# A change to a kernel

A Trainium2 kernel in Tile. Each change is traced through the code before it is run; then its result is given, and at the end why.

## The inputs

The reference program's inputs, by name, type and shape:

~~~text
x: float32 [4, 256, 56, 56]
L0_conv_w1: float32 [32, 256]
L0_conv_b1: float32 [32]
L0_conv_w2: float32 [32, 256]
L0_conv_b2: float32 [32]
L0_conv_w3: float32 [256, 256]
L0_conv_b3: float32 [256]
L0_conv_wp: float32 [2, 2]
L0_conv_bp: float32 [2]
L0_conv_bn1_g: float32 [34]
L0_conv_bn1_b: float32 [34]
L0_conv_bn1_m: float32 [34]
L0_conv_bn1_v: float32 [34]
L0_conv_cw1: float32 [32, 34]
L0_conv_bn2_g: float32 [32]
L0_conv_bn2_b: float32 [32]
L0_conv_bn2_m: float32 [32]
L0_conv_bn2_v: float32 [32]
L0_conv_cw2: float32 [32, 32]
L0_conv_cb2: float32 [32]
L1_attn_qkv_w: float32 [768, 256]
L1_attn_qkv_b: float32 [768]
L1_attn_proj_w: float32 [256, 256]
L1_attn_proj_b: float32 [256]
L1_ffn_attention_mask: float32 [8, 1, 1, 4096]
L1_ffn_wr: float32 [256, 1]
L1_ffn_br: float32 [1]
L1_ffn_w1: float32 [256, 1024]
L1_ffn_b1: float32 [1024]
L1_ffn_w2: float32 [1024, 256]
L1_ffn_b2: float32 [256]
~~~

## The kernel

This version passes the check below. Parts that the changes do not touch are left out, as marked.

~~~python
from contextlib import ExitStack
import concourse.bass as bass
import concourse.tile as tile
from concourse import mybir
from concourse._compat import with_exitstack
F32 = mybir.dt.float32
BF16 = mybir.dt.bfloat16
AF = mybir.ActivationFunctionType
ALU = mybir.AluOpType
AX = mybir.AxisListType
PSUM = bass.MemoryType.PSUM
DRAM = bass.MemoryType.DRAM
P = 128
NB = 4
C = 256
H = W = 56
HW = H * W
KS = 7
PAD = 3
KK = KS * KS
WP = W + 2 * PAD
REL = 32
SH = 8
BN_EPS = GN_EPS = 1e-5
LN_EPS = 1e-5
NH = 8
DH = 32
SCALE = DH**-0.5
CSHIFT = 5.0
FF = 4 * C
TOPK = int(0.5 * HW) - 1
CH = 8 * W
NCH = HW // CH
NT = (HW + P - 1) // P
COLS = (
# ... lines 36 to 41 left out
COL = {name: i for i, name in enumerate(COLS)}
def view(t, offset, dims):
    return bass.AP(t.tensor, t.offset + offset, [list(t.ap[0])] + [list(d) for d in dims])
def bn_affine(nc, pool, par, n, eps, tag):
    s = pool.tile([n, 1], F32, tag=f"{tag}s", name=f"{tag}s")
    nc.scalar.activation(s, par[:, 3:4], AF.Sqrt, bias=eps)
    nc.vector.reciprocal(s, s)
    nc.vector.tensor_tensor(s, s, par[:, 0:1], ALU.mult)
    t = pool.tile([n, 1], F32, tag=f"{tag}t", name=f"{tag}t")
    nc.vector.tensor_tensor(t, s, par[:, 2:3], ALU.mult)
    nc.vector.tensor_tensor(t, par[:, 1:2], t, ALU.subtract)
    return s, t
@with_exitstack
def conv_layer(ctx: ExitStack, tc: tile.TileContext, d, xs: bass.AP):
    nc = tc.nc
    x = d["x"]
    const = ctx.enter_context(tc.tile_pool(name="conv_const", bufs=1))
    dram = ctx.enter_context(tc.tile_pool(name="conv_dram", bufs=1, space=DRAM))
    x3d = dram.tile([P, SH, H, WP], F32, name="x3d")
    ppd = dram.tile([2, WP, WP], F32, name="ppd")
    posd = dram.tile([2, KK, HW], F32, name="posd")
    par = const.tile([P, len(COLS)], F32, name="par")
    nc.sync.dma_start(par, d["par"])
    pposs = const.tile([2 * KK, 4], F32, name="pposs")
    nc.scalar.dma_start(pposs, d["par_pos"])
    ident = const.tile([P, P], F32, name="ident")
    nc.scalar.dma_start(ident, d["ident"])
    gavg = const.tile([P, P], F32, name="gavg")
    nc.scalar.dma_start(gavg, d["gavg"])
    w12 = const.tile([P, 2, 2, REL], F32, name="w12")
    nc.scalar.dma_start(w12[:, 0], d["w1T"].rearrange("(c p) o -> p c o", p=P))
    nc.scalar.dma_start(w12[:, 1], d["w2T"].rearrange("(c p) o -> p c o", p=P))
    w3 = const.tile([P, 2, C], F32, name="w3")
    nc.scalar.dma_start(w3, d["w3T"].rearrange("(c p) o -> p c o", p=P))
    cw1 = const.tile([P, P], F32, name="cw1")
    nc.scalar.dma_start(cw1, d["cw1_diag"])
    cw1p = const.tile([2, P], F32, name="cw1p")
    nc.scalar.dma_start(cw1p, d["cw1_pos"])
    cw2 = const.tile([P, P], F32, name="cw2")
    nc.scalar.dma_start(cw2, d["cw2_diag"])
    eps = const.tile([P, 1], F32, name="eps")
    nc.vector.memset(eps, GN_EPS)
    col = lambda name: par[:, COL[name] : COL[name] + 1]
    a1 = const.tile([P, HW], F32, name="a1")
    a2 = const.tile([P, WP, WP], F32, name="a2")
    with ExitStack() as pre:
        xp = pre.enter_context(tc.tile_pool(name="x", bufs=NB))
        sp = pre.enter_context(tc.tile_pool(name="pre_small", bufs=2))
        stp = pre.enter_context(tc.tile_pool(name="stag", bufs=2))
        ps = pre.enter_context(tc.tile_pool(name="pre_psum", bufs=4, space=PSUM))
        pss = pre.enter_context(tc.tile_pool(name="pre_psum_small", bufs=2, space=PSUM))
        xn = []
        for n in range(NB):
            t = xp.tile([P, 2, HW], F32, tag="x", name=f"x{n}")
# ... lines 96 to 101 left out
        sh1 = const.tile([P, 1], F32, name="sh1")
        nc.vector.tensor_scalar(sh1, s1, col("b1"), t1, ALU.mult, ALU.add)
        sh2 = const.tile([P, 1], F32, name="sh2")
        nc.vector.tensor_scalar(sh2, s1, col("b2"), None, ALU.mult)
        with tc.tile_pool(name="pos", bufs=1) as pp:
            wp = pp.tile([2, 2], F32, name="wp")
            nc.sync.dma_start(wp, d["wpT"])
            bp = pp.tile([2, 1], F32, name="bp")
            nc.sync.dma_start(bp, d["bp"])
            ppf = ppd.rearrange("j h w -> j (h w)")
            for i in range(0, WP * WP, CH):
                n = min(CH, WP * WP - i)
                loc = pp.tile([2, CH], F32, tag="loc", name=f"loc{i}", bufs=3)
                nc.sync.dma_start(loc[:, :n], d["loc"][:, i : i + n])
                pst = pss.tile([P, CH], F32, tag="small", name=f"pst{i}")
                nc.tensor.matmul(pst[:2, :n], wp, loc[:, :n], start=True, stop=True)
                pt = pp.tile([2, CH], F32, tag="pt", name=f"pt{i}", bufs=3)
                nc.scalar.activation(pt[:, :n], pst[:2, :n], AF.Identity, bias=bp)
                nc.sync.dma_start(ppf[:, i : i + n], pt[:, :n])
            cen = pp.tile([2 * KK, H, W], F32, name="cen")
            shf = pp.tile([2 * KK, H, W], F32, name="shf")
# ... lines 123 to 140 left out
        for n in range(NB):
            mv = sp.tile([P, 2, 2], F32, tag="mv", name=f"mv{n}")
            for c in range(2):
                st = sp.tile([P, NCH, 6], F32, tag="st", name=f"st{n}_{c}")
# ... lines 145 to 147 left out
            pm = pss.tile([P, CH], F32, tag="small", name=f"pm{n}")
            nc.tensor.matmul(pm[:, 0:2], gavg, mv[:, :, 0], start=True, stop=True)
            gm = sp.tile([P, 2], F32, tag="gm", name=f"gm{n}")
            nc.vector.tensor_copy(gm, pm[:, 0:2])
            dv = sp.tile([P, 2], F32, tag="dv", name=f"dv{n}")
# ... lines 153 to 155 left out
            pv = pss.tile([P, CH], F32, tag="small", name=f"pv{n}")
            nc.tensor.matmul(pv[:, 0:2], gavg, dv, start=True, stop=True)
            rs = sp.tile([P, 2], F32, tag="rs", name=f"rs{n}")
# ... lines 159 to 165 left out
        for q in range(NCH):
            f = slice(q * CH, (q + 1) * CH)
            for i in range(2):
                pt = ps.tile([P, 512], F32, tag="ps", name=f"px{i}_{q}")
# ... lines 170 to 183 left out
            stag = stp.tile([P, NB * 2, 8, WP], F32, tag="stag", name=f"stag{q}")
            for n in range(NB):
                for g in range(2):
                    pt = ps.tile([P, 512], F32, tag="ps", name=f"p3_{q}_{n}_{g}")
# ... lines 188 to 216 left out
    RB = 4
    RS = 2
    FS = RS * W
    KF = KS * FS
    x_nat = x.rearrange("n (l s) f -> (n l) s f", s=SH)
    xs_nat = xs.rearrange("n (l s) f -> (n l) s f", s=SH)
    x3p = ctx.enter_context(tc.tile_pool(name="x3", bufs=2))
    xrp = ctx.enter_context(tc.tile_pool(name="xr", bufs=2))
    lp = ctx.enter_context(tc.tile_pool(name="logits", bufs=2))
    yp = ctx.enter_context(tc.tile_pool(name="y", bufs=2))
    prp = ctx.enter_context(tc.tile_pool(name="prod", bufs=4))
    smp = ctx.enter_context(tc.tile_pool(name="soft", bufs=2))
    mm = ctx.enter_context(tc.tile_pool(name="mm", bufs=2, space=PSUM))
    accp = ctx.enter_context(tc.tile_pool(name="acc", bufs=2, space=PSUM))
    for b in range(H // RB):
        r0 = b * RB
        x3 = x3p.tile([P, SH, RB + 2 * PAD, WP], F32, tag="x3", name=f"x3_{b}")
        lo, hi = max(r0 - PAD, 0), min(r0 + RB + PAD, H)
# ... lines 235 to 238 left out
        xr = xrp.tile([P, SH, RB * W], F32, tag="xr", name=f"xr_{b}")
        nc.sync.dma_start(xr, x_nat[:, :, r0 * W : (r0 + RB) * W])
        for s in range(RB // RS):
            rr = r0 + s * RS
            at = f"{b}_{s}"
            lg = lp.tile([P, KK, FS], F32, tag="lg", name=f"lg_{at}")
            lgf = lg.rearrange("p k f -> p (k f)")
            pos = lp.tile([2, KK, FS], F32, tag="pos", name=f"pos_{at}")
            nc.sync.dma_start(pos, posd[:, :, rr * W : rr * W + FS])
            posf = pos.rearrange("j k f -> j (k f)")
            for ki in range(KS):
                y1 = yp.tile([P, KF], F32, tag="y1", name=f"y1_{at}_{ki}")
# ... lines 251 to 257 left out
                p1 = mm.tile([P, 2, 512], F32, tag="mm", name=f"p1_{at}_{ki}")
# ... lines 259 to 264 left out
                y2 = yp.tile([P, KF], F32, tag="y2", name=f"y2_{at}_{ki}")
# ... lines 266 to 269 left out
                p2 = mm.tile([P, 2, 512], F32, tag="mm", name=f"p2_{at}_{ki}")
# ... lines 271 to 278 left out
            mx = smp.tile([P, FS], F32, tag="mx", name=f"mx_{at}")
# ... lines 280 to 282 left out
            rz = smp.tile([P, FS], F32, tag="rz", name=f"rz_{at}")
            nc.vector.tensor_reduce(rz, lg.rearrange("p k f -> p f k"), AX.X, ALU.add)
            nc.vector.reciprocal(rz, rz)
            acc = accp.tile([P, 2, 512], F32, tag="acc", name=f"acc_{at}")
            for k in range(KK):
                ki, kj = divmod(k, KS)
                pr = prp.tile([P, SH * FS], F32, tag="pr", name=f"pr_{at}_{k}")
                nc.vector.tensor_tensor(
                    pr.rearrange("p (s h w) -> p s h w", s=SH, h=RS),
                    x3[:, :, s * RS + ki : s * RS + ki + RS, kj : kj + W],
                    view(lg, k * FS, [[0, SH], [W, RS], [1, W]]),
                    ALU.mult,
                )
                for g in range(2):
                    nc.tensor.matmul(
                        acc[:, g, : 4 * FS], ident, pr[:, g * 4 * FS : (g + 1) * 4 * FS],
                        start=k == 0, stop=k == KK - 1,
                    )
            at_s = slice(s * FS, (s + 1) * FS)
            o = smp.tile([P, SH, FS], F32, tag="o", name=f"o_{at}")
            for g in range(2):
                nc.vector.tensor_tensor(
                    o[:, 4 * g : 4 * g + 4],
                    acc[:, g, : 4 * FS].rearrange("p (s f) -> p s f", s=4),
                    view(rz, 0, [[0, 4], [1, FS]]),
                    ALU.mult,
                )
            nc.gpsimd.tensor_tensor(xr[:, :, at_s], xr[:, :, at_s], o, ALU.add)
        nc.scalar.dma_start(xs_nat[:, :, r0 * W : (r0 + RB) * W], xr)
def layer_norm(nc, ps, pool, mean_w, eps, src, dst, n, width, at):
    p = ps.tile([P, 2, 512], F32, tag="mm", name=f"ln_p_{at}")
    for c in range(2):
        nc.tensor.matmul(p[:, 0, :n], mean_w, src[:, c], start=c == 0, stop=c == 1)
    xc = pool.tile([P, 2, width], F32, tag="ln_xc", name=f"ln_xc_{at}")
    nc.vector.tensor_tensor(
        xc[:, :, :n], src, p[:, 0:1, :n].to_broadcast([P, 2, n]), ALU.subtract
    )
    nc.scalar.activation(dst, xc[:, :, :n], AF.Square)
    for c in range(2):
        nc.tensor.matmul(p[:, 1, :n], mean_w, dst[:, c], start=c == 0, stop=c == 1)
    rs = pool.tile([P, 1, width], F32, tag="ln_rs", name=f"ln_rs_{at}")
    nc.scalar.activation(rs[:, 0, :n], p[:, 1, :n], AF.Sqrt, bias=eps)
    nc.vector.reciprocal(rs[:, 0, :n], rs[:, 0, :n])
    nc.vector.tensor_tensor(
        dst, xc[:, :, :n], rs[:, :, :n].to_broadcast([P, 2, n]), ALU.mult
    )
@with_exitstack
def attn_layer(ctx: ExitStack, tc: tile.TileContext, d, xs: bass.AP, ts: bass.AP):
    nc = tc.nc
    const = ctx.enter_context(tc.tile_pool(name="attn_const", bufs=1))
    tp = ctx.enter_context(tc.tile_pool(name="t", bufs=2))
    qkp = ctx.enter_context(tc.tile_pool(name="qk", bufs=1))
    lnp = ctx.enter_context(tc.tile_pool(name="attn_ln", bufs=2))
    wkp = ctx.enter_context(tc.tile_pool(name="wk", bufs=3))
    outp = ctx.enter_context(tc.tile_pool(name="attn_out", bufs=2))
    mm = ctx.enter_context(tc.tile_pool(name="attn_mm", bufs=2, space=PSUM))
    accp = ctx.enter_context(tc.tile_pool(name="attn_acc", bufs=4, space=PSUM))
    par = const.tile([P, len(COLS)], F32, name="apar")
    nc.sync.dma_start(par, d["par"])
    col = lambda name: par[:, COL[name] : COL[name] + 1]
    wqkv = const.tile([P, 2, 3 * C], F32, name="wqkv")
    nc.sync.dma_start(wqkv, d["qkv_wT"].rearrange("(c p) o -> p c o", p=P))
    wo = const.tile([P, 2, C], F32, name="wo")
    nc.sync.dma_start(wo, d["proj_wT"].rearrange("(c p) o -> p c o", p=P))
    vb = const.tile([P, C], F32, name="vb")
    nc.sync.dma_start(vb, d["v_b"].to_broadcast([P, C]))
    mean_w = const.tile([P, P], F32, name="amean")
    nc.vector.memset(mean_w, 1.0 / C)
    eps = const.tile([P, 1], F32, name="aeps")
    nc.vector.memset(eps, LN_EPS)
    five = const.tile([P, 1], F32, name="five")
    nc.vector.memset(five, CSHIFT)
    QB = 512
    for b in range(NB):
        t = tp.tile([P, 2, HW], F32, tag="t", name=f"t{b}")
        for q in range(0, HW, QB):
            n = min(QB, HW - q)
            nc.sync.dma_start(
                t[:, :, q : q + n], xs[b, :, q : q + n].rearrange("(c p) f -> p c f", p=P)
            )
        qk = [qkp.tile([P, 2, HW], F32, tag=f"qk{i}", name=f"qk{i}_{b}") for i in range(2)]
        v = qkp.tile([P, NT, NH // 2, 3, DH], F32, tag="v", name=f"v_{b}")
        nc.gpsimd.memset(v[:, :, :, 1], 1.0)
        for q in range(0, HW, QB):
            n = min(QB, HW - q)
            at = f"{b}_{q}"
            xn = lnp.tile([P, 2, QB], F32, tag="xn", name=f"xn_{at}")
            layer_norm(nc, mm, lnp, mean_w, eps, t[:, :, q : q + n], xn[:, :, :n], n, QB, at)
            for i, name in enumerate("qk"):
                p = mm.tile([P, 2, 512], F32, tag="mm", name=f"p{name}_{at}")
                for g in range(2):
                    o = (2 * i + g) * P
                    for c in range(2):
                        nc.tensor.matmul(
                            p[:, g, :n], wqkv[:, c, o : o + P], xn[:, c, :n],
                            start=c == 0, stop=c == 1,
                        )
                for g in range(2):
                    nc.vector.tensor_scalar(
                        qk[i][:, g, q : q + n], p[:, g, :n], col(f"{name}_{g}"), None, ALU.add
                    )
            for m in range(0, n, 2 * P):
                p = mm.tile([P, 2, 512], F32, tag="mm", name=f"pv_{at}_{m}")
                for j in range(2):
                    mj = m + j * P
                    if mj >= n:
                        continue
                    mn = min(P, n - mj)
                    for c in range(2):
                        nc.tensor.matmul(
                            p[:mn, j, :C], xn[:, c, mj : mj + mn], wqkv[:, c, 2 * C :],
                            start=c == 0, stop=c == 1,
                        )
                    nc.vector.tensor_tensor(
                        v[:mn, (q + mj) // P, :, 0::2],
                        p[:mn, j, :C].rearrange("p (h i d) -> p h i d", i=2, d=DH),
                        vb[:mn].rearrange("p (h i d) -> p h i d", i=2, d=DH),
                        ALU.add,
                    )
        for q in range(NCH):
            f = slice(q * CH, (q + 1) * CH)
            oT = outp.tile([P, 2, CH], F32, tag="oT", name=f"oT_{b}_{q}")
            for g in range(2):
                at = f"{b}_{q}_{g}"
                qz = outp.tile([P, 4, CH], F32, tag="qz", name=f"qz_{at}")
                nc.gpsimd.memset(qz, 0.0)
                for j in range(4):
                    r = slice(j * DH, (j + 1) * DH)
                    nc.vector.tensor_copy(qz[r, j], qk[0][r, g, f])
                acc = [
                    accp.tile([P, 512], F32, tag="acc", name=f"acc{i}_{at}") for i in range(2)
                ]
                for m in range(NT):
                    m0 = m * P
                    mn = min(P, HW - m0)
                    wk = []
                    for i in range(2):
                        p = mm.tile([P, 2, 512], F32, tag="mm", name=f"s{i}_{at}_{m}")
                        for j in range(2):
                            nc.tensor.matmul(
                                p[:mn, j, :CH], qk[1][:, g, m0 : m0 + mn], qz[:, 2 * i + j],
                                start=True, stop=True,
                            )
                        w = wkp.tile([P, 2, CH], F32, tag="w", name=f"w{i}_{at}_{m}")
                        nc.scalar.activation(
                            w[:mn], p[:mn, :, :CH], AF.Square, bias=five[:mn], scale=SCALE
                        )
                        wk.append(w)
                    for i in range(2):
                        for j in range(2):
                            nc.tensor.matmul(
                                acc[i][j * 2 * DH : (j + 1) * 2 * DH, :CH],
                                v[:mn, m, g * 2 + i, j : j + 2].rearrange("p i d -> p (i d)"),
                                wk[i][:mn, j],
                                start=m == 0, stop=m == NT - 1,
                            )
                rec = lnp.tile([P, CH], F32, tag="rec", name=f"rec_{at}")
                for i in range(2):
                    for j in range(2):
                        o = slice((2 * i + j) * DH, (2 * i + j + 1) * DH)
                        val, den = 3 * j * DH, (1 + j) * DH
                        nc.vector.reciprocal(rec[o], acc[i][den : den + DH, :CH])
                        nc.vector.tensor_tensor(
                            oT[o, g], acc[i][val : val + DH, :CH], rec[o], ALU.mult
                        )
            p = mm.tile([P, 2, 512], F32, tag="mm", name=f"po_{b}_{q}")
            for c in range(2):
                for g in range(2):
                    nc.tensor.matmul(
                        p[:, c, :CH], wo[:, g, c * P : (c + 1) * P], oT[:, g],
                        start=g == 0, stop=g == 1,
                    )
            y = outp.tile([P, 2, CH], F32, tag="y", name=f"y_{b}_{q}")
            for c in range(2):
                nc.vector.scalar_tensor_tensor(
                    y[:, c], p[:, c, :CH], col(f"pb_{c}"), t[:, c, f], ALU.add, ALU.add
                )
            nc.sync.dma_start(ts[b, :, f].rearrange("(c p) f -> p c f", p=P), y)
@with_exitstack
def ffn_layer(ctx: ExitStack, tc: tile.TileContext, d, ts: bass.AP, out: bass.AP):
    nc = tc.nc
    const = ctx.enter_context(tc.tile_pool(name="ffn_const", bufs=1))
    tp = ctx.enter_context(tc.tile_pool(name="ft", bufs=2))
    up = ctx.enter_context(tc.tile_pool(name="u", bufs=2))
    rp = ctx.enter_context(tc.tile_pool(name="rank", bufs=2))
    lnp = ctx.enter_context(tc.tile_pool(name="ffn_ln", bufs=2))
    hp = ctx.enter_context(tc.tile_pool(name="h", bufs=2))
    cp = ctx.enter_context(tc.tile_pool(name="cmp", bufs=4))
    mm = ctx.enter_context(tc.tile_pool(name="ffn_mm", bufs=2, space=PSUM))
    ps1 = ctx.enter_context(tc.tile_pool(name="ffn_ps1", bufs=2, space=PSUM))
    ps2 = ctx.enter_context(tc.tile_pool(name="ffn_ps2", bufs=1, space=PSUM))
    par = const.tile([P, len(COLS)], F32, name="fpar")
    nc.sync.dma_start(par, d["par"])
    col = lambda name: par[:, COL[name] : COL[name] + 1]
    w1 = const.tile([P, 2, FF], F32, name="fw1")
    nc.sync.dma_start(w1, d["ffn_w1"].rearrange("(c p) o -> p c o", p=P))
    w2 = const.tile([P, FF // P, C], F32, name="fw2")
    nc.sync.dma_start(w2, d["ffn_w2"].rearrange("(c p) o -> p c o", p=P))
    ident = const.tile([P, P], F32, name="fident")
    nc.sync.dma_start(ident, d["ident"])
    later = const.tile([P, P], F32, name="later")
    nc.sync.dma_start(later, d["later"])
    mean_w = const.tile([P, P], F32, name="fmean")
    nc.vector.memset(mean_w, 1.0 / C)
    eps = const.tile([P, 1], F32, name="feps")
    nc.vector.memset(eps, LN_EPS)
    ones = const.tile([P, P], BF16, name="ones")
    nc.vector.memset(ones, 1.0)
    wr = const.tile([P, 2, P], F32, name="wr")
# ... lines 492 to 494 left out
    for b in range(NB):
        t = tp.tile([P, 2, HW], F32, tag="t", name=f"ft{b}")
        u = up.tile([P, 2, HW], F32, tag="u", name=f"u{b}")
        wrow = rp.tile([P, HW], F32, tag="wrow", name=f"wrow{b}")
# ... lines 499 to 501 left out
        for q in range(NCH):
# ... lines 503 to 505 left out
            p = ps1.tile([P, 512], F32, tag="ps1", name=f"pw_{at}")
# ... lines 507 to 510 left out
        wcol = rp.tile([P, NT], F32, tag="wcol", name=f"wcol{b}")
        for m in range(0, full, 8):
            e = min(full, m + 8)
            diag = rp.tile([P, 8, P], F32, tag="diag", name=f"diag{b}_{m}", bufs=1)
# ... lines 515 to 519 left out
        if full < NT:
            n = HW - full * P
            last = rp.tile([P, 8, P], F32, tag="diag", name=f"last{b}", bufs=1)
# ... lines 523 to 526 left out
        for q in range(NCH):
            f0, f1 = q * CH, (q + 1) * CH
            at = f"{b}_{q}"
            pr = ps1.tile([P, 512], F32, tag="ps1", name=f"pr_{at}")
            for m in range(NT):
                m0 = m * P
                mn = min(P, HW - m0)
                before = cp.tile([P, CH], BF16, tag="cmp", name=f"cmp_{at}_{m}")
# ... lines 535 to 544 left out
                if a < z:
                    eq = cp.tile([P, P], BF16, tag="eq", name=f"eq_{at}_{m}")
# ... lines 547 to 557 left out
            mw = cp.tile([P, CH], F32, tag="mw", name=f"mw_{at}", bufs=2)
# ... lines 559 to 561 left out
            h = hp.tile([P, FF // P, CH], F32, tag="h", name=f"h_{at}")
            for k in range(0, FF // P, 2):
                p = mm.tile([P, 2, 512], F32, tag="mm", name=f"ph_{at}_{k}")
# ... lines 565 to 573 left out
            p = ps2.tile([P, 2, 512], F32, tag="ps2", name=f"py_{at}")
            y = hp.tile([P, 2, CH], F32, tag="y", name=f"fy_{at}")
# ... lines 576 to 586 left out
def tile_hybrid(tc: tile.TileContext, d, out: bass.AP):
    with tc.tile_pool(name="scratch", bufs=1, space=DRAM) as dram:
        xs = dram.tile([NB, C, HW], F32, name="xs")
        ts = dram.tile([NB, C, HW], F32, name="ts")
        conv_layer(tc, d, xs)
        attn_layer(tc, d, xs, ts)
        ffn_layer(tc, d, ts, out)
def layouts(inputs):
    import numpy as np
    f = lambda k: np.asarray(inputs[k])
    c = lambda k: f(f"L0_conv_{k}")
    rep = lambda a: np.tile(a, NB)
# ... lines 599 to 602 left out
    cols["b1"], cols["b2"], cols["cb2"] = rep(c("b1")), rep(c("b2")), rep(c("cb2"))
    def halves(name, a, n=2):
        for i in range(n):
            cols[f"{name}_{i}"] = a[i * P : (i + 1) * P]
    halves("b3", c("b3").reshape(REL, SH).T.reshape(-1))
    halves("q", f("L1_attn_qkv_b")[:C])
    halves("k", f("L1_attn_qkv_b")[C : 2 * C])
    halves("pb", f("L1_attn_proj_b"))
    halves("fb1", f("L1_ffn_b1"), 8)
    halves("fb2", f("L1_ffn_b2"))
    cols["br"] = np.tile(f("L1_ffn_br"), P)
    halves("wr", f("L1_ffn_wr")[:, 0])
    def diag(w):
        out = np.zeros((P, P), np.float32)
        for n in range(NB):
            out[n * REL : (n + 1) * REL, n * REL : (n + 1) * REL] = w.T
        return out
    def reflected(n):
        lin = np.linspace(-1.0, 1.0, n, dtype=np.float32)
        return np.pad(lin, PAD, mode="reflect")
    g = np.arange(P) // (C // 32)
    cw1 = c("cw1")
    return {
        "x": f("x").reshape(NB, C, HW),
        "par": np.stack([cols[k] for k in COLS], axis=1),
        "par_pos": np.repeat(
            np.stack([c(f"bn1_{k}")[REL:] for k in "gbmv"], axis=1), KK, axis=0
        ),
        "ident": np.eye(P, dtype=np.float32),
        "gavg": (g[:, None] == g[None, :]).astype(np.float32) / np.float32(C // 32),
        "later": (np.arange(P)[None, :] > np.arange(P)[:, None]).astype(np.float32),
        "loc": np.stack(
            [
                np.broadcast_to(reflected(W)[None, :], (WP, WP)),
                np.broadcast_to(reflected(H)[:, None], (WP, WP)),
            ]
        ).reshape(2, WP * WP),
        "wpT": c("wp").T,
        "bp": c("bp")[:, None],
        "w1T": c("w1").T,
        "w2T": c("w2").T,
        "w3T": c("w3").reshape(REL, SH, C).transpose(1, 0, 2).reshape(C, C).T,
        "cw1_diag": diag(cw1[:, :REL]),
        "cw1_pos": np.tile(cw1[:, REL:].T, (1, NB)),
        "cw2_diag": diag(c("cw2")),
        "qkv_wT": f("L1_attn_qkv_w").T,
        "v_b": f("L1_attn_qkv_b")[None, 2 * C :],
# ... lines 650 to 653 left out
def kernel(**inputs):
    import numpy as np
    import concourse.bacc as bacc
    from concourse.bass_utils import run_bass_kernel_spmd
    nc = bacc.Bacc("TRN2", target_bir_lowering=False, num_devices=1)
    arrays, d = {}, {}
    for name, a in layouts(inputs).items():
        a = np.ascontiguousarray(a)
        arrays[f"in_{name}"] = a
        d[name] = nc.dram_tensor(
            f"in_{name}", a.shape, mybir.dt.from_np(a.dtype), kind="ExternalInput"
        ).ap()
    out = nc.dram_tensor("out", (NB, C, HW), F32, kind="ExternalOutput").ap()
    with tile.TileContext(nc) as tc:
        tile_hybrid(tc, d, out)
    r = run_bass_kernel_spmd(nc, [arrays], core_ids=[0])
    return r.results[0]["out"].reshape(NB, C, H, W)
~~~

## The check

Each version is built for the chip and then run in the instruction-level simulator with its race detector on. The run must end, and the outputs must be finite and agree with the reference within bounds. A version can fail by a data race, a semaphore race, a deadlock, NaN or inf, wrong values, a read of memory that it has not written, or a refusal by the build. The simulator fills memory that was never written with NaN and refuses most reads of bytes that still belong to an earlier tile. Tile gives a tile its slot at its first write; tiles of one tag take their slots in the order in which the code first writes them, while other ready work may be reordered; a deadlock over slots is found when the kernel is built.

## Change 1, to the kernel above

~~~diff
--- before.py
+++ after.py
@@ -5,6 +5,7 @@
 from concourse._compat import with_exitstack
 F32 = mybir.dt.float32
 BF16 = mybir.dt.bfloat16
+F32R = mybir.dt.float32r
 AF = mybir.ActivationFunctionType
 ALU = mybir.AluOpType
 AX = mybir.AxisListType
@@ -326,136 +327,287 @@
     nc.vector.tensor_tensor(
         dst, xc[:, :, :n], rs[:, :, :n].to_broadcast([P, 2, n]), ALU.mult
     )
+def split(nc, h, l, x):
+    nc.vector.tensor_copy(h, x)
+    nc.gpsimd.tensor_tensor(l, x, h.bitcast(F32), ALU.subtract)
 @with_exitstack
 def attn_layer(ctx: ExitStack, tc: tile.TileContext, d, xs: bass.AP, ts: bass.AP):
     nc = tc.nc
     const = ctx.enter_context(tc.tile_pool(name="attn_const", bufs=1))
-    tp = ctx.enter_context(tc.tile_pool(name="t", bufs=2))
-    qkp = ctx.enter_context(tc.tile_pool(name="qk", bufs=1))
-    lnp = ctx.enter_context(tc.tile_pool(name="attn_ln", bufs=2))
-    wkp = ctx.enter_context(tc.tile_pool(name="wk", bufs=3))
+    tp = ctx.enter_context(tc.tile_pool(name="t", bufs=1))
+    lnp = ctx.enter_context(tc.tile_pool(name="attn_ln", bufs=3))
+    kp = ctx.enter_context(tc.tile_pool(name="kphi", bufs=2))
+    qp = ctx.enter_context(tc.tile_pool(name="q", bufs=1))
+    smp = ctx.enter_context(tc.tile_pool(name="attn_small", bufs=2))
+    sqp = ctx.enter_context(tc.tile_pool(name="sq", bufs=3))
     outp = ctx.enter_context(tc.tile_pool(name="attn_out", bufs=2))
-    mm = ctx.enter_context(tc.tile_pool(name="attn_mm", bufs=2, space=PSUM))
-    accp = ctx.enter_context(tc.tile_pool(name="attn_acc", bufs=4, space=PSUM))
+    mm = ctx.enter_context(tc.tile_pool(name="attn_mm", bufs=1, space=PSUM))
+    ftp = ctx.enter_context(tc.tile_pool(name="attn_ft", bufs=2, space=PSUM))
+    accp = ctx.enter_context(tc.tile_pool(name="attn_acc", bufs=1, space=PSUM))
+    HR = DH // 2
     par = const.tile([P, len(COLS)], F32, name="apar")
     nc.sync.dma_start(par, d["par"])
     col = lambda name: par[:, COL[name] : COL[name] + 1]
-    wqkv = const.tile([P, 2, 3 * C], F32, name="wqkv")
-    nc.sync.dma_start(wqkv, d["qkv_wT"].rearrange("(c p) o -> p c o", p=P))
+    ident = const.tile([P, P], F32, name="aident")
+    nc.sync.dma_start(ident, d["ident"])
+    wkv = const.tile([P, 2, 2, 2 * P], F32, name="wkv")
+    nc.sync.dma_start(wkv, d["kv_wT"].rearrange("(c p) g o -> p c g o", p=P))
+    wq = const.tile([P, 2, C], F32, name="wq")
+    nc.sync.dma_start(wq, d["q_wT"].rearrange("(c p) o -> p c o", p=P))
     wo = const.tile([P, 2, C], F32, name="wo")
     nc.sync.dma_start(wo, d["proj_wT"].rearrange("(c p) o -> p c o", p=P))
-    vb = const.tile([P, C], F32, name="vb")
-    nc.sync.dma_start(vb, d["v_b"].to_broadcast([P, C]))
-    mean_w = const.tile([P, P], F32, name="amean")
-    nc.vector.memset(mean_w, 1.0 / C)
+    kvb = const.tile([P, 2, 2, P], F32, name="kvb")
+    nc.sync.dma_start(kvb, d["kv_b"].to_broadcast([P, 2, 2, P]))
+    nc.vector.tensor_scalar(kvb[:, :, 0], kvb[:, :, 0], SCALE, None, ALU.mult)
     eps = const.tile([P, 1], F32, name="aeps")
     nc.vector.memset(eps, LN_EPS)
-    five = const.tile([P, 1], F32, name="five")
-    nc.vector.memset(five, CSHIFT)
-    QB = 512
+    hsum = const.tile([P, DH], F32, name="hsum")
+    nc.sync.dma_start(hsum, d["head_sum"])
+    psel = const.tile([P, 8, P], F32R, name="psel")
+    psel16 = const.tile([P, 2, P], F32R, name="psel16")
+    hbc = const.tile([P, 4, P], F32R, name="hbc")
+    with tc.tile_pool(name="attn_load", bufs=1) as lp:
+        for i, (dst, name, n) in enumerate(
+            ((psel, "pair_sum", 8), (psel16, "pair_sum16", 2), (hbc, "head_bc", 4))
+        ):
+            x = lp.tile([P, n, P], F32, name=f"al{i}")
+            nc.sync.dma_start(x, d[name].rearrange("n p o -> p n o"))
+            nc.vector.tensor_copy(dst, x)
+    bd = [[const.tile([P, P], F32, name=f"bd{i}_{g}") for i in range(3)] for g in range(2)]
+    for g in range(2):
+        for i in range(3):
+            nc.gpsimd.memset(bd[g][i], 0.0)
+    K0, KA, KR = DH, 2 * DH, 2 * DH + 1
+    NF = 2 * DH + 1 + 17 * DH
+    NA, NBF = DH + 1 + 8 * DH, 8 * DH + HR
     for b in range(NB):
-        t = tp.tile([P, 2, HW], F32, tag="t", name=f"t{b}")
-        for q in range(0, HW, QB):
-            n = min(QB, HW - q)
-            nc.sync.dma_start(
-                t[:, :, q : q + n], xs[b, :, q : q + n].rearrange("(c p) f -> p c f", p=P)
+        xn = tp.tile([P, 2, HW], F32, tag="xn", name=f"xn{b}")
+        for m in range(NT):
+            mn = min(P, HW - m * P)
+            f = slice(m * P, m * P + mn)
+            at = f"{b}_{m}"
+            if m % 4 == 0:
+                n = min(4 * P, HW - m * P)
+                t = lnp.tile([P, 2, 4 * P], F32, tag="t", name=f"t_{at}", bufs=2)
+                nc.sync.dma_start(
+                    t[:, :, :n], xs[b, :, m * P : m * P + n].rearrange("(c p) f -> p c f", p=P)
+                )
+            p = mm.tile([P, 2, P], F32, tag="mm", name=f"tt_{at}")
+            for c in range(2):
+                nc.tensor.transpose(p[:mn, c], t[:, c, m % 4 * P : m % 4 * P + mn], ident)
+            st = lnp.tile([P, 6], F32, tag="st", name=f"st_{at}")
+            nc.vector.bn_stats(st[:mn], p[:mn].rearrange("p c f -> p (c f)"))
+            mv = lnp.tile([P, 2], F32, tag="mv", name=f"mv_{at}")
+            nc.vector.bn_aggr(mv[:mn], st[:mn])
+            rs = lnp.tile([P, 1], F32, tag="rs", name=f"rs_{at}")
+            nc.scalar.activation(rs[:mn], mv[:mn, 1:2], AF.Sqrt, bias=eps[:mn])
+            nc.vector.reciprocal(rs[:mn], rs[:mn])
+            xt = lnp.tile([P, 2, P], F32, tag="xt", name=f"xt_{at}")
+            nc.vector.tensor_scalar(
+                xt[:mn], p[:mn], mv[:mn, 0:1], rs[:mn], ALU.subtract, ALU.mult
             )
-        qk = [qkp.tile([P, 2, HW], F32, tag=f"qk{i}", name=f"qk{i}_{b}") for i in range(2)]
-        v = qkp.tile([P, NT, NH // 2, 3, DH], F32, tag="v", name=f"v_{b}")
-        nc.gpsimd.memset(v[:, :, :, 1], 1.0)
-        for q in range(0, HW, QB):
-            n = min(QB, HW - q)
-            at = f"{b}_{q}"
-            xn = lnp.tile([P, 2, QB], F32, tag="xn", name=f"xn_{at}")
-            layer_norm(nc, mm, lnp, mean_w, eps, t[:, :, q : q + n], xn[:, :, :n], n, QB, at)
-            for i, name in enumerate("qk"):
-                p = mm.tile([P, 2, 512], F32, tag="mm", name=f"p{name}_{at}")
-                for g in range(2):
-                    o = (2 * i + g) * P
-                    for c in range(2):
+            p = mm.tile([P, 2, P], F32, tag="mm", name=f"tx_{at}")
+            for c in range(2):
+                nc.tensor.transpose(p[:, c, :mn], xt[:mn, c], ident[:mn, :mn])
+            nc.scalar.activation(xn[:, :, f], p[:, :, :mn], AF.Copy)
+        oT = tp.tile([P, 2, HW], F32, tag="oT", name=f"oT{b}")
+        for g in range(2):
+            bg = f"{b}_{g}"
+            acc = accp.tile([P, 2, 512], F32, tag="T", name=f"T_{bg}")
+            GO = 512 - DH - 1
+            for m in range(NT):
+                mn = min(P, HW - m * P)
+                f = slice(m * P, m * P + mn)
+                at = f"{bg}_{m}"
+                p = mm.tile([P, 2, P], F32, tag="mm", name=f"kv_{at}")
+                for c in range(2):
+                    nc.tensor.matmul(
+                        p[:mn].rearrange("p c f -> p (c f)"), xn[:, c, f], wkv[:, c, g],
+                        start=c == 0, stop=c == 1,
+                    )
+                phi = kp.tile([P, 4, NF], F32, tag="phi", name=f"phi_{at}")
+                v = kp.tile([P, P], F32, tag="v", name=f"v_{at}")
+                nc.gpsimd.memset(phi[:, :, KA : KA + 1], 1.0)
+                nc.vector.scalar_tensor_tensor(
+                    phi[:mn, :, :DH], p[:mn, 0].rearrange("p (h i) -> p h i", i=DH), SCALE,
+                    kvb[:mn, g, 0].rearrange("p (h i) -> p h i", i=DH), ALU.mult, ALU.add,
+                )
+                nc.vector.tensor_tensor(v[:mn], p[:mn, 1], kvb[:mn, g, 1], ALU.add)
+                nc.gpsimd.tensor_copy(phi[:mn, :, K0 : K0 + DH], phi[:mn, :, :DH])
+                for eng, h0, h1 in ((nc.vector, 0, 3), (nc.gpsimd, 3, 4)):
+                    e = phi[:mn, h0:h1]
+                    eng.tensor_tensor(
+                        view(e, KR, [[NF, h1 - h0], [DH, 17], [1, DH]]),
+                        view(e, 0, [[NF, h1 - h0], [0, 17], [1, DH]]),
+                        view(e, 0, [[NF, h1 - h0], [1, 17], [1, DH]]),
+                        ALU.mult,
+                    )
+                flags = dict(start=m == 0, stop=m == NT - 1)
+                for i, (o, n) in enumerate(((K0, NA), (K0 + NA, NBF))):
+                    for h in range(4):
+                        r = slice(h * DH, (h + 1) * DH)
                         nc.tensor.matmul(
-                            p[:, g, :n], wqkv[:, c, o : o + P], xn[:, c, :n],
-                            start=c == 0, stop=c == 1,
+                            acc[r, i, :n], v[:mn, r], phi[:mn, h, o : o + n], **flags
                         )
-                for g in range(2):
+                for h in range(4):
+                    r = slice(h * DH, (h + 1) * DH)
+                    nc.tensor.matmul(
+                        acc[r, 0, GO:], phi[:mn, h, :DH], phi[:mn, h, K0 : K0 + DH + 1], **flags
+                    )
+            lo = smp.tile([P, 2 * DH], F32, tag="lo", name=f"lo_{bg}")
+            nc.vector.memset(lo[:, DH + HR :], 0.0)
+            nc.scalar.activation(lo[:, :DH], acc[:, 0, :DH], AF.Copy, scale=2 * CSHIFT)
+            nc.scalar.activation(lo[:, DH : DH + HR], acc[:, 1, 8 * DH : 8 * DH + HR], AF.Copy)
+            cv = smp.tile([P, 1], F32, tag="cv", name=f"cv_{bg}")
+            nc.scalar.activation(cv, acc[:, 0, DH : DH + 1], AF.Copy, scale=CSHIFT * CSHIFT)
+            sk = smp.tile([P, 1], F32, tag="sk", name=f"sk_{bg}")
+            nc.scalar.activation(sk, acc[:, 0, GO + DH :], AF.Copy, scale=2 * CSHIFT)
+            for h in range(4):
+                r = slice(h * DH, (h + 1) * DH)
+                nc.vector.tensor_copy(bd[g][2][r, r], acc[r, 0, GO : GO + DH])
+            td = smp.tile([P, 2, 8, 2, DH], F32, tag="td", name=f"td_{bg}", bufs=1)
+            for i, o in ((0, DH + 1), (1, 0)):
+                nc.scalar.activation(
+                    td[:, i], view(acc[:, i], o, [[DH, 8], [0, 2], [1, DH]]), AF.Copy
+                )
+            tdf = td.rearrange("p a r t i -> p (a r t i)")
+            tc_ = smp.tile([P, 16, DH], F32, tag="tc", name=f"tc_{bg}", bufs=1)
+            for i, o in ((0, DH + 1), (1, 0)):
+                nc.scalar.activation(
+                    tc_[:, 8 * i : 8 * i + 8],
+                    acc[:, i, o : o + 8 * DH].rearrange("p (r i) -> p r i", i=DH), AF.Copy,
+                )
+            tcf = tc_.rearrange("p r i -> p (r i)")
+            r1 = smp.tile([P, 2, DH], F32, tag="r1", name=f"r1_{bg}")
+            nc.vector.tensor_reduce(
+                r1[:, 0], view(tdf, 2 * DH, [[1, DH], [2 * DH, 15]]), AX.X, ALU.add
+            )
+            nc.vector.tensor_reduce(
+                r1[:, 1], view(tdf, 3 * DH - 1, [[1, DH], [2 * DH - 1, 15]]), AX.X, ALU.add
+            )
+            nc.vector.tensor_tensor(r1[:, 0], r1[:, 0], r1[:, 1], ALU.add)
+            nc.vector.tensor_tensor(
+                r1[:, 1].rearrange("p (a i) -> p a i", a=2),
+                r1[:, 0].rearrange("p (a i) -> p a i", a=2),
+                view(lo, DH, [[0, 2], [1, HR]]), ALU.add,
+            )
+            nc.vector.tensor_tensor(tc_[:, 0], tc_[:, 0], r1[:, 1], ALU.subtract)
+            p = mm.tile([P, 4, P], F32, tag="mm", name=f"tm_{bg}")
+            for j in range(4):
+                nc.tensor.transpose(p[:, j], tcf[:, j * P : (j + 1) * P], ident)
+            mt = smp.tile([P, 4, P], F32, tag="mt", name=f"mt_{bg}")
+            nc.scalar.activation(mt, p, AF.Copy)
+            p = mm.tile([P, P], F32, tag="mm", name=f"tl_{bg}")
+            nc.tensor.transpose(p[: 2 * DH], lo, ident)
+            for i in range(2):
+                for h in range(4):
+                    r = slice(h * DH, (h + 1) * DH)
+                    nc.vector.tensor_copy(bd[g][i][r, r], p[i * DH : (i + 1) * DH, r])
+            qf = qp.tile([P, HW], F32, tag="qf", name=f"qf_{bg}")
+            qa = [qp.tile([P, HW], F32R, tag=f"qa{i}", name=f"qa{i}_{bg}") for i in range(2)]
+            rd = smp.tile([P, 2, CH], F32, tag="rd", name=f"rd_{bg}", bufs=1)
+            for q in range(NCH):
+                f = slice(q * CH, (q + 1) * CH)
+                at = f"{bg}_{q}"
+                p = mm.tile([P, CH], F32, tag="mm", name=f"pq_{at}")
+                for c in range(2):
+                    nc.tensor.matmul(
+                        p, wq[:, c, g * P : (g + 1) * P], xn[:, c, f], start=c == 0, stop=c == 1
+                    )
+                nc.scalar.activation(qf[:, f], p, AF.Identity, bias=col(f"q_{g}"))
+                qh = outp.tile([P, CH], F32R, tag="qh", name=f"qh_{at}")
+                ql = outp.tile([P, CH], F32R, tag="ql", name=f"ql_{at}")
+                split(nc, qh, ql, qf[:, f])
+                for i in range(2):
+                    r = slice(i * 2 * DH, (i + 1) * 2 * DH)
+                    nc.sync.dma_start(qa[i][: 2 * DH, f].bitcast(F32), qh[r].bitcast(F32))
+                    nc.sync.dma_start(qa[i][2 * DH :, f].bitcast(F32), ql[r].bitcast(F32))
+                p = mm.tile([P, CH], F32, tag="mm", name=f"py_{at}")
+                nc.tensor.matmul(p, bd[g][2], qf[:, f], start=True, stop=True)
+                yq = outp.tile([P, CH], F32, tag="yq", name=f"yq_{at}")
+                nc.vector.scalar_tensor_tensor(yq, p, sk, qf[:, f], ALU.add, ALU.mult)
+                if q % 4 == 0:
+                    n = min(4, NCH - q) * DH
+                    pd = mm.tile([P, CH], F32, tag="mm", name=f"pd_{at}")
+                r = slice(q % 4 * DH, (q % 4 + 1) * DH)
+                nc.tensor.matmul(pd[r], hsum, yq, start=True, stop=True)
+                if q == 3 or q == NCH - 1:
                     nc.vector.tensor_scalar(
-                        qk[i][:, g, q : q + n], p[:, g, :n], col(f"{name}_{g}"), None, ALU.add
-                    )
-            for m in range(0, n, 2 * P):
-                p = mm.tile([P, 2, 512], F32, tag="mm", name=f"pv_{at}_{m}")
-                for j in range(2):
-                    mj = m + j * P
-                    if mj >= n:
-                        continue
-                    mn = min(P, n - mj)
-                    for c in range(2):
+                        rd[:n, q // 4], pd[:n], CSHIFT * CSHIFT * HW, None, ALU.add
+                    )
+            rh = smp.tile([P, 2, CH], F32R, tag="rh", name=f"rh_{bg}", bufs=1)
+            rl = smp.tile([P, 2, CH], F32R, tag="rl", name=f"rl_{bg}", bufs=1)
+            for i in range(2):
+                n = min(4, NCH - 4 * i) * DH
+                nc.vector.reciprocal(rd[:n, i], rd[:n, i])
+                split(nc, rh[:n, i], rl[:n, i], rd[:n, i])
+            def squares(q, j):
+                f = slice(q * CH, (q + 1) * CH)
+                at = f"{bg}_{q}_{j}"
+                sq = []
+                for i in range(2):
+                    p = ftp.tile([P, 2, 512], F32, tag="ft", name=f"ft_{at}_{i}")
+                    s = sqp.tile([P, 2, CH], F32, tag="sq", name=f"sq_{at}_{i}", bufs=4)
+                    for e in range(2):
                         nc.tensor.matmul(
-                            p[:mn, j, :C], xn[:, c, mj : mj + mn], wqkv[:, c, 2 * C :],
-                            start=c == 0, stop=c == 1,
+                            p[:, e, :CH], psel[:, e * 4 + j], qa[i][:, f], start=True, stop=True
                         )
-                    nc.vector.tensor_tensor(
-                        v[:mn, (q + mj) // P, :, 0::2],
-                        p[:mn, j, :C].rearrange("p (h i d) -> p h i d", i=2, d=DH),
-                        vb[:mn].rearrange("p (h i d) -> p h i d", i=2, d=DH),
-                        ALU.add,
-                    )
+                    nc.scalar.activation(s, p[:, :, :CH], AF.Square)
+                    sq.append(s)
+                s16 = None
+                if j == 3:
+                    p = ftp.tile([P, 2, 512], F32, tag="ft", name=f"f16_{at}")
+                    for i in range(2):
+                        nc.tensor.matmul(
+                            p[:, 0, :CH], psel16[:, i], qa[i][:, f], start=i == 0, stop=i == 1
+                        )
+                    s16 = sqp.tile([P, CH], F32, tag="s16", name=f"s16_{at}", bufs=2)
+                    nc.scalar.activation(s16, p[:, 0, :CH], AF.Square)
+                return sq, s16
+            steps = [(q, j) for q in range(NCH) for j in range(4)]
+            ahead = squares(*steps[0])
+            for i_step, (q, j) in enumerate(steps):
+                f = slice(q * CH, (q + 1) * CH)
+                at = f"{bg}_{q}"
+                sq, s16 = ahead
+                if i_step + 1 < len(steps):
+                    ahead = squares(*steps[i_step + 1])
+                if j == 0:
+                    num = mm.tile([P, CH], F32, tag="num", name=f"num_{at}", bufs=1)
+                    nc.tensor.matmul(num, bd[g][0], qf[:, f], start=True, stop=False)
+                for h in range(4):
+                    r = slice(h * DH, (h + 1) * DH)
+                    nc.tensor.matmul(
+                        num[r], mt[:, j, r], sq[h // 2][:, h % 2], start=False, stop=False
+                    )
+                if j < 3:
+                    continue
+                nc.tensor.matmul(num, bd[g][1], s16, start=False, stop=True)
+                pr = mm.tile([P, CH], F32, tag="mm", name=f"pr_{at}")
+                n = min(4, NCH - 4 * (q // 4)) * DH
+                for i, x in enumerate((rh, rl)):
+                    nc.tensor.matmul(
+                        pr, hbc[:n, q % 4], x[:n, q // 4], start=i == 0, stop=i == 1
+                    )
+                rb = outp.tile([P, CH], F32, tag="rb", name=f"rb_{at}")
+                nc.scalar.activation(rb, pr, AF.Copy)
+                nc.vector.scalar_tensor_tensor(oT[:, g, f], num, cv, rb, ALU.add, ALU.mult)
         for q in range(NCH):
             f = slice(q * CH, (q + 1) * CH)
-            oT = outp.tile([P, 2, CH], F32, tag="oT", name=f"oT_{b}_{q}")
-            for g in range(2):
-                at = f"{b}_{q}_{g}"
-                qz = outp.tile([P, 4, CH], F32, tag="qz", name=f"qz_{at}")
-                nc.gpsimd.memset(qz, 0.0)
-                for j in range(4):
-                    r = slice(j * DH, (j + 1) * DH)
-                    nc.vector.tensor_copy(qz[r, j], qk[0][r, g, f])
-                acc = [
-                    accp.tile([P, 512], F32, tag="acc", name=f"acc{i}_{at}") for i in range(2)
-                ]
-                for m in range(NT):
-                    m0 = m * P
-                    mn = min(P, HW - m0)
-                    wk = []
-                    for i in range(2):
-                        p = mm.tile([P, 2, 512], F32, tag="mm", name=f"s{i}_{at}_{m}")
-                        for j in range(2):
-                            nc.tensor.matmul(
-                                p[:mn, j, :CH], qk[1][:, g, m0 : m0 + mn], qz[:, 2 * i + j],
-                                start=True, stop=True,
-                            )
-                        w = wkp.tile([P, 2, CH], F32, tag="w", name=f"w{i}_{at}_{m}")
-                        nc.scalar.activation(
-                            w[:mn], p[:mn, :, :CH], AF.Square, bias=five[:mn], scale=SCALE
-                        )
-                        wk.append(w)
-                    for i in range(2):
-                        for j in range(2):
-                            nc.tensor.matmul(
-                                acc[i][j * 2 * DH : (j + 1) * 2 * DH, :CH],
-                                v[:mn, m, g * 2 + i, j : j + 2].rearrange("p i d -> p (i d)"),
-                                wk[i][:mn, j],
-                                start=m == 0, stop=m == NT - 1,
-                            )
-                rec = lnp.tile([P, CH], F32, tag="rec", name=f"rec_{at}")
-                for i in range(2):
-                    for j in range(2):
-                        o = slice((2 * i + j) * DH, (2 * i + j + 1) * DH)
-                        val, den = 3 * j * DH, (1 + j) * DH
-                        nc.vector.reciprocal(rec[o], acc[i][den : den + DH, :CH])
-                        nc.vector.tensor_tensor(
-                            oT[o, g], acc[i][val : val + DH, :CH], rec[o], ALU.mult
-                        )
-            p = mm.tile([P, 2, 512], F32, tag="mm", name=f"po_{b}_{q}")
+            t = lnp.tile([P, 2, 4 * P], F32, tag="t", name=f"tr{b}_{q}", bufs=2)
+            nc.sync.dma_start(
+                t[:, :, :CH], xs[b, :, f].rearrange("(c p) f -> p c f", p=P)
+            )
+            y = outp.tile([P, 2, CH], F32, tag="y", name=f"y_{b}_{q}")
             for c in range(2):
+                p = mm.tile([P, CH], F32, tag="mm", name=f"po_{b}_{q}_{c}")
                 for g in range(2):
                     nc.tensor.matmul(
-                        p[:, c, :CH], wo[:, g, c * P : (c + 1) * P], oT[:, g],
+                        p, wo[:, g, c * P : (c + 1) * P], oT[:, g, f],
                         start=g == 0, stop=g == 1,
                     )
-            y = outp.tile([P, 2, CH], F32, tag="y", name=f"y_{b}_{q}")
-            for c in range(2):
                 nc.vector.scalar_tensor_tensor(
-                    y[:, c], p[:, c, :CH], col(f"pb_{c}"), t[:, c, f], ALU.add, ALU.add
+                    y[:, c], p, col(f"pb_{c}"), t[:, c, :CH], ALU.add, ALU.add
                 )
             nc.sync.dma_start(ts[b, :, f].rearrange("(c p) f -> p c f", p=P), y)
 @with_exitstack
@@ -620,6 +772,29 @@
     def reflected(n):
         lin = np.linspace(-1.0, 1.0, n, dtype=np.float32)
         return np.pad(lin, PAD, mode="reflect")
+    kvb = f("L1_attn_qkv_b")[C:].reshape(2, 2, P)
+    kvw = f("L1_attn_qkv_w")[C:].reshape(2, 2, P, C)
+    i = np.arange(P)
+    head_sum = (i[:, None] // DH == np.arange(DH)[None, :] // (DH // 4)).astype(np.float32)
+    head_bc = np.stack(
+        [(i[:, None] == DH * q + 8 * (i[None, :] // DH)).astype(np.float32) for q in range(4)]
+    )
+    def pair_sums():
+        s = np.zeros((2, 4, 2, 2, DH, 4, DH), np.float32)
+        for e in range(2):
+            for r in range(DH // 2):
+                for a in range(DH):
+                    s[e, r // 4, :, e, a, r % 4, a] = 1
+                    s[e, r // 4, :, e, (a + r) % DH, r % 4, a] = 1
+        return s.reshape(8, P, P)
+    def pair_sums16():
+        s = np.zeros((2, 2, 2, DH, 2, 2, DH), np.float32)
+        for t in range(2):
+            for e in range(2):
+                for a in range(DH):
+                    s[t, :, e, a, t, e, a] = 1
+                    s[t, :, e, (a + DH // 2) % DH, t, e, a] = 1
+        return s.reshape(2, P, P)
     g = np.arange(P) // (C // 32)
     cw1 = c("cw1")
     return {
@@ -645,8 +820,13 @@
         "cw1_diag": diag(cw1[:, :REL]),
         "cw1_pos": np.tile(cw1[:, REL:].T, (1, NB)),
         "cw2_diag": diag(c("cw2")),
-        "qkv_wT": f("L1_attn_qkv_w").T,
-        "v_b": f("L1_attn_qkv_b")[None, 2 * C :],
+        "kv_b": np.stack([kvb[s, g] for g in range(2) for s in (0, 1)]).reshape(1, 2, 2, P),
+        "kv_wT": kvw.transpose(3, 1, 0, 2).reshape(C, 2, 2 * P),
+        "q_wT": f("L1_attn_qkv_w")[:C].T,
+        "pair_sum": pair_sums(),
+        "pair_sum16": pair_sums16(),
+        "head_sum": head_sum,
+        "head_bc": head_bc,
         "proj_wT": f("L1_attn_proj_w").T,
         "ffn_w1": f("L1_ffn_w1"),
         "ffn_w2": f("L1_ffn_w2"),
~~~

### Trace

1. The diff, hunk by hunk.
   - Imports: adds `F32R`.
   - `split`: a Vector copy plus a GpSimd subtract.
   - `attn_layer` pools: `attn_mm` goes from `bufs=2` to `bufs=1`; `attn_ft` (2) and `attn_acc` (1) are PSUM; `kphi`, `q`, `attn_small`, `sq` are SBUF.
   - Constants: `wkv`, `wq`, `kvb`, `hsum`, `psel`, `psel16`, `hbc`, six `bd`, with temporary pool `attn_load`.
   - Layer norm: transposes through tag `mm`.
   - Moments: `phi`, `v` into `acc` of two banks.
   - Extraction: `lo`, `cv`, `sk`, `td`, `tc_`, `r1`, `mt`.
   - Query loop: `qf`, `qa`, `yq`, `pd`, `rd`, `rh`, `rl`.
   - Step loop: `squares`, `num`, `pr`, `oT`.
   - Output loop: tags `t`, `y`, `mm`.
   - `layouts`: new arrays in place of `qkv_wT` and `v_b`.

2. PSUM total. Tag `mm` is at most `[P, 4, P]` F32, 2048 bytes, one bank, with one slot. Tag `num` takes one bank. `ft` is two banks times two slots, so four. `acc` takes two. The sum is 1 + 1 + 4 + 2 = 8 banks, which fits exactly.

3. SBUF total in bytes per partition.
   - `xn` and `oT`: 50176.
   - `attn_ln`: `t` 8192, `xt` 3072, small tiles about 288.
   - `kphi`: 2 × (9744 + 512) = 20512.
   - `q`: 3 × 12544 = 37632.
   - `attn_small`: `lo` 512, `cv`/`sk` about 128, `td` 4096, `tc` 2048, `r1` 512, `mt` 4096, `rd`/`rh`/`rl` 10752, together 22144.
   - `sq`: 14336 + 3584 = 17920.
   - `attn_out`: 14336 + 7168 = 21504.
   - Constants: about 21300 with `par` (its column list is partly left out).
   - The sum is about 202740, and 209908 while `attn_load` adds 7168. The Trainium skill's SBUF page leaves about 208 KiB, 212992 bytes. It fits by roughly 3 KB.

4. Layer norm. `NT` is 25, and the last tile has `mn` = 64. At m=0, `t` loads 512 columns and serves m=0 to 3; at m=24, n=64 and the slice `0:64` is read. `tt` is written by two transposes, then read by `bn_stats` and `tensor_scalar`. `tx` is written only after `xt`, so `tt` has no reader left that depends on `tx`. One slot suffices here.

5. Is every byte of `phi` written before it is read? `NF` = 65 + 544 = 609. Columns 0:32 hold k, 32:64 its copy, 64 the one, and 65:609 the products. The shifted source reaches 16 + 31 = 47, inside the copy. The matmuls read 0:32, 32:321 and 321:593. For m=24 all reads use `:mn`. No gap appears.

6. The accumulation groups in `acc`. At m=0, `acc[r, 0, :289]` is issued with `start=True`. Later at m=0, `acc[r, 0, GO:]`, GO = 479, is also issued with `start=True`, in the same bank and the same 32-partition quadrant. The Trainium skill's PSUM page says that such a start clears the written-bits over the whole bank and quadrant, leaving the data. At m=1 the first group has `start=False`, finds clear bits and overwrites. The first 128 tokens are lost from `acc[:, 0, :289]`, which feeds `lo`, `cv`, `td` and `tc_`; m=2 to 24 then accumulate. Bank 1 and the `GO:` group keep all 25 terms. The numerator would be off by about 128/3136 of those sums. That is a value fault on a chip, if the kernel ever runs there.

7. Extraction. `tm` fills one bank and is copied to `mt`, then `tl` takes the slot. `lo` is written in 0:48 by copies and 48:64 by the memset, so the transpose reads written bytes. The order of the `mm` tiles is linear here.

8. The query loop at q=0. `p` (`pq`) takes the single `mm` slot, and is released once the activation writes `qf[:, 0:448]`. `p` (`py`) takes it next, and is released by the `yq` instruction. Then `q % 4 == 0` makes `pd = mm.tile([P, CH], F32, tag="mm", ...)`, first written by `nc.tensor.matmul(pd[r], hsum, yq, ...)` at r = 0:32. The slot now belongs to `pd_0`.

9. The loop at q=1. Does `pd` give the slot back before it is wanted? The first `mm` write is the new `pq` matmul, and the pool has one slot. `pd` is next accessed by the `hsum` matmuls of q=1, 2, 3, and read by `rd[:n, q // 4], pd[:n]` only under `if q == 3 or q == NCH - 1`. Its release depends on all of those. The q=1 `hsum` matmul reads `yq` of q=1, which reads `qf[:, 448:896]`, written by the activation that reads `pq` of q=1. So `pq_1` waits for `pd_0`'s release, and that release waits for `pq_1`.

10. Could reordering or another slot break the cycle? Tiles of one tag are first written in code order, and `pd_0` precedes `pq_1`. The `pq` and `py` tiles carry no `bufs` override; only `num` does, and it has its own tag. `rd` at q=3 cannot be moved ahead, since it reads the partitions written at q=1 to 3. Nothing breaks the cycle. It arises at b=0, g=0.

11. Remaining places, briefly. In the step loop, `num` has its own bank, starts whole with `bd[g][0]`, and later pieces use `start=False`; `pr` releases through `rb`. `ft` has two slots and each is freed by its Square, so the look-ahead adds no cycle; `sq` has four slots against two tiles per step and one step ahead. `rd[:n, 1]` uses n=96, matching the partitions written by q=4 to 6. The GpSimd instructions printed use SBUF operands only.

12. Weighing. Space closes in step 3, and PSUM fits at eight banks. Two faults remain: the cleared bits of step 6 and the slot cycle of steps 8 to 10. The cycle holds on every schedule and is met when slots are assigned during the build, before any value is computed, so it ranks first. The forecast is a deadlock over the single `mm` slot held by `pd` across the query loop.

Verdict before the run: it deadlocks (chance of passing: 2 in 100).

### Result

The version deadlocked.

~~~text
DeadlockException: Deadlock detected!
Tile tr0_2_12620 (needed by I-12621, InstDMACopy from kernel.py::598) is waiting for a slot of tag 't' of pool 'attn_ln' (bufs=2); all of that tag's slots are held by tr0_0_12596, tr0_1_12608.
Tile phi_0_1_2_11404 (needed by I-11406, InstMemset from kernel.py::430) is waiting for a slot of tag 'phi' of pool 'kphi' (bufs=2); all of that tag's slots are held by phi_0_1_0_11358, phi_0_1_1_11381.
Tile lo_1_1_14914 (needed by I-14915, InstMemset from kernel.py::458) is waiting for a slot of tag 'lo' of pool 'attn_small' (bufs=2); all of that tag's slots are held by lo_0_1_11930, lo_1_0_13672.
Tile pq_0_0_1_10751 (needed by I-10752, InstMatmult from kernel.py::514) is waiting for a slot of tag 'mm' of pool 'attn_mm' (bufs=1); all of that tag's slots are held by pd_0_0_0_10749.
If the tiles on a line above must be live at the same time, raise bufs= for their tag or give some of them another tag.
  line 847, in kernel: with tile.TileContext(nc) as tc:
~~~

## Trying a fix

Steps 8 to 10 found this cycle: `pd_0_0_0_10749` holds the one `mm` slot while `pq_0_0_1_10751` waits in I-10752. The `tr0_2`, `phi_0_1_2` and `lo_1_1` lines name later work. `pd` needs another bank, and step 6's bit clearing needs one start per bank.

~~~diff
--- before.py
+++ after.py
@@ -443,16 +443,17 @@
                         ALU.mult,
                     )
-                flags = dict(start=m == 0, stop=m == NT - 1)
+                for h in range(4):
+                    r = slice(h * DH, (h + 1) * DH)
+                    nc.tensor.matmul(
+                        acc[r, 0, GO:], phi[:mn, h, :DH], phi[:mn, h, K0 : K0 + DH + 1],
+                        start=m == 0, stop=m == NT - 1,
+                    )
                 for i, (o, n) in enumerate(((K0, NA), (K0 + NA, NBF))):
                     for h in range(4):
                         r = slice(h * DH, (h + 1) * DH)
                         nc.tensor.matmul(
-                            acc[r, i, :n], v[:mn, r], phi[:mn, h, o : o + n], **flags
+                            acc[r, i, :n], v[:mn, r], phi[:mn, h, o : o + n],
+                            start=m == 0 and i == 1, stop=m == NT - 1,
                         )
-                for h in range(4):
-                    r = slice(h * DH, (h + 1) * DH)
-                    nc.tensor.matmul(
-                        acc[r, 0, GO:], phi[:mn, h, :DH], phi[:mn, h, K0 : K0 + DH + 1], **flags
-                    )
             lo = smp.tile([P, 2 * DH], F32, tag="lo", name=f"lo_{bg}")
             nc.vector.memset(lo[:, DH + HR :], 0.0)
@@ -529,5 +530,5 @@
                 if q % 4 == 0:
                     n = min(4, NCH - q) * DH
-                    pd = mm.tile([P, CH], F32, tag="mm", name=f"pd_{at}")
+                    pd = mm.tile([P, CH], F32, tag="num", name=f"pd_{at}", bufs=1)
                 r = slice(q % 4 * DH, (q % 4 + 1) * DH)
                 nc.tensor.matmul(pd[r], hsum, yq, start=True, stop=True)
~~~

`pd` shares the `num` bank, idle during the query loop: two `pd` tiles end in `rd` before the first `num`, so PSUM stays at eight banks. The `GO:` matmuls clear bank 0 once per quadrant; the moments then overwrite at m=0 and add afterwards. Reordering should not put the moments first. Remaining risks are a hidden race, a float32r refusal or accuracy, which leaves a pass likely. Chance of passing: 82 in 100.

The patched version stopped with an error in the simulator.

~~~text
RuntimeError: I-10680: start=False matmul into T_0_0_10112 outside an open accumulation group in that PSUM bank (none started, already stopped, or the data belongs to another group): missing start=True?
~~~

### A second try, on top of the first

The slot cycle is gone: the build ended and the simulator ran. The first patch fell short in its stops. A token tile takes 23 numbers, as `phi_0_1_0_11358` and `phi_0_1_1_11381` show, so m=24 begins near 10665, after `T_0_0_10112`; I-10680 is then the first moment matmul of m=24, i=0 and h=0. Just before it, the four `GO:` matmuls ran with `stop=m == NT - 1`, true there, and closed the group of their bank and quadrant. The moment with `start=False` found it "already stopped". Both column ranges are one group per quadrant, opened by `GO:` at m=0, so only its last matmul may stop it. That is the i=0 moment of each head at m=24, which already carries the stop; the `GO:` one must not.

~~~diff
--- before.py
+++ after.py
@@ -447,5 +447,5 @@
                     nc.tensor.matmul(
                         acc[r, 0, GO:], phi[:mn, h, :DH], phi[:mn, h, K0 : K0 + DH + 1],
-                        start=m == 0, stop=m == NT - 1,
+                        start=m == 0, stop=False,
                     )
                 for i, (o, n) in enumerate(((K0, NA), (K0 + NA, NBF))):
~~~

Each quadrant of bank 0 now has one start, by `GO:` at m=0, and one stop, by its i=0 moment at m=24; bank 1 keeps its own pair. The moments of m=0 to 23 already passed in this form. The risk is that the stop is not taken to cover the `GO:` columns when `sk` and `bd[g][2]` read them, though the last run's stop did reach across columns. Later code, with float32r and `num`, has not yet been reached. Chance of passing: 84 in 100.

The patched version passed the check.

The last run confirms that the build ends, that the simulator accepts the starts and stops, and that the values agree; the patched version was not run on a chip. The patch cures the fault. It gives up an overlap: `pd` and `num` share a bank, so the first `num` of a `g` waits until `rd` has read the last `pd`. The `GO:` matmuls moved first were not tested alone, so that hunk is not proven.

## Why change 1 failed

The rule for the slots: a tile takes its slot at its first write, in code order within a tag, as the check's text says, and keeps it until its last access. A tile that is still open therefore cannot share a single slot with a newer tile on which one of its own later accesses, a read or a write, depends. Before the change `attn_mm` had `bufs=2`, and the tiles that stayed open over the `m` loop were in the separate pool `attn_acc`.

The rule for the second fault, from the Trainium skill's PSUM page, is that a start clears the written-bits over the bank in each quadrant written, so groups that share both and are open at once may have only one start, issued first. The page also allows a memset to zero with no start at all. The simulator adds that a matmul with `start=False`, issued as the ones here are, must come before the stop of that group. On the chip the stop has no observable effect, so the moved stop answers the check alone, while the single start guards the values. Before the change the two `j` groups of each `acc[i]` lay in different quadrants.

On a chip. The build stops while the instructions are being ordered, so no program exists and nothing reaches a chip.

The trace in hindsight. The forecast was right, and steps 8 to 10 decided it. The byte sum of step 3 recounts to 202740, and 209908 with `attn_load`, under 212992; its `par` term rests on left-out columns. The deadlock itself did not settle the values. The fault of step 6 follows from the PSUM page, but no run showed its wrong values. The patched version does not have it: the `GO:` matmuls carry the one start of bank 0 in each quadrant, and the i=0 moments rely on it. The run between showed a stop issued too early. The first try did not bring that defect in, it only changed which matmuls it hits: in change 1 the i=0 moments carry the stop at m=24 and the `GO:` matmuls follow them with `start=False` in the same bank and quadrant. Step 6 looked at the starts alone and missed this.

To carry over. When a change leaves a tag with fewer slots, list every tile of the tag that stays open while newer tiles of it are written, and check whether any later read or write of that tile depends on a newer one that would find no free slot.
